# A change to a kernel

A Trainium2 kernel in raw Bass. Each change is traced through the code before it is run; then its result is given, and at the end why.

## The inputs

The reference program's inputs, by name, type and shape:

~~~text
x: float32 [3125, 256]
src: int32 [100000]
dst: int32 [100000]
edge_attr_3: float32 [100000, 3]
edge_attr_4: float32 [100000, 4]
edge_attr_8: float32 [100000, 8]
edge_weight: float32 [100000]
L0_gnn_W6: float32 [256, 256]
L0_gnn_b6: float32 [256]
L0_gnn_W7: float32 [256, 256]
L0_gnn_b7: float32 [256]
L0_gnn_Wp: float32 [256, 256]
L0_gnn_bp: float32 [256]
L1_gnn_w1_s: float32 [64, 64]
L1_gnn_w1_v: float32 [64, 64]
L1_gnn_wsc_s: float32 [64, 64]
L1_gnn_wsc_v: float32 [64, 64]
L1_gnn_w2_s: float32 [128, 64]
L1_gnn_w2_v: float32 [128, 64]
L1_gnn_fc_w1: float32 [8, 64]
L1_gnn_fc_w2: float32 [64, 64]
L1_gnn_fc_w3: float32 [64, 256]
L1_gnn_g_s: float32 [64]
L1_gnn_g_v: float32 [64]
L2_gnn_W: float32 [256, 256]
L2_gnn_a_src: float32 [8, 32]
L2_gnn_a_dst: float32 [8, 32]
L2_gnn_edge_W: float32 [256, 3]
L2_gnn_edge_b: float32 [256]
L2_gnn_bias: float32 [256]
L3_gnn_W: float32 [256, 256]
L3_gnn_b: float32 [256]
~~~

## The kernel

This version passes the check below. Parts that the changes do not touch are left out, as marked.

~~~python
from contextlib import ExitStack
import numpy as np
import concourse.bass as bass
from concourse import mybir
F32, I32, BF16 = mybir.dt.float32, mybir.dt.int32, mybir.dt.bfloat16
ALU, ACT, AX = mybir.AluOpType, mybir.ActivationFunctionType, mybir.AxisListType
def up(n, m):
    return -(-n // m) * m
P = 128
N, E, D = 3125, 100000, 256
NB = -(-N // P)
NPAD = NB * P
LAST = N - (NB - 1) * P
BJ = 16
EJ = up(-(-E // P), BJ)
EF = E - (P - 1) * EJ
PADS = EJ - EF
SUB = 32
NBD = NPAD // SUB
H, HD = 8, 32
MUL = 64
NCD = up((E + (P - 1) * -(-N // SUB)) // P, 16)
GS = 2
NUS = up((E + (GS * P - 1) * NB) // (GS * P), 16)
NCS = NUS * GS
RD, RS = 8, 16
D_IDX, D_DL, D_W, D_EA, D_ONE, D_DL32 = 0, 1, 2, 3, 6, 7
S_IDX, S_SL, S_SH, S_EA = 0, 1, 2, 6
TW = D + H
BIG = float(2.0 ** 100)
EPS0, EPS1 = 1e-12, 1e-5
class Signal:
    def __init__(self, sem):
        self.s, self.base = sem, 0
    def n(self, k):
        return self.base + k
    def over(self, k):
        self.base += k
class Slots:
    def __init__(self, sems):
        self.sems, self.base = sems, [0] * len(sems)
    def s(self, c, ring):
        return self.sems[c % ring]
    def n(self, c, ring):
        return self.base[c % ring] + 16 * (c // ring + 1)
    def over(self, items, ring):
        for c in range(items):
            self.base[c % ring] += 16
class Numbers:
    def __init__(self, eng, regs, row, top):
        self.eng, self.regs, self.row, self.top, self.first = eng, regs, row, top, None
    def at(self, i):
        if self.first != i // 16:
            self.first = i // 16
            self.eng.load(self.regs, self.row[0:1, self.first * 16:self.first * 16 + 16])
        return self.eng.snap(self.regs[i % 16], min_val=0, max_val=self.top)
def program(nc, t, out):
    with ExitStack() as ctx:
        v, a, pe, g, sp = nc.vector, nc.scalar, nc.tensor, nc.gpsimd, nc.sync
        known = {}
        def signal(name):
            if name not in known:
                known[name] = Signal(ctx.enter_context(nc.semaphore(name)))
            return known[name]
        def again(old, count):
            new = Signal(old.s)
            new.over(old.base + count)
            return new
        def slots(name, n):
            return Slots([ctx.enter_context(nc.semaphore(f"{name}{k}")) for k in range(n)])
        def dram(name, shape, dt=F32):
            return nc.dram_tensor(name, shape, dt, kind="Internal").ap()
        def sb(name, width, dt=F32, parts=P):
            return ctx.enter_context(nc.sbuf_tensor(name, [parts, width], dt))[:, :]
        ps = [ctx.enter_context(nc.psum_tensor(f"bank{i}", [P, 512], F32))[:, :] for i in range(8)]
        rec_d_dram, rec_s_dram = dram("rec_d", (P * NCD + PADS, RD)), dram("rec_s", (P * NCS + PADS, RS))
        key_dram = [dram(f"key_dram{k}", (EJ, P)) for k in range(2)]
        x_table, h6_table = dram("x_table", (NPAD, TW)), dram("h6_table", (NPAD, D))
# ... lines 79 to 84 left out
        JD, JS = up(NCD, P) // P, up(NUS, P) // P
# ... lines 86 to 104 left out
        def cut(buf, at, n, *dims):
            r = buf[:, at:at + n]
            if len(dims) == 2:
                r = r.rearrange("p (a b) -> p a b", a=dims[0])
            if len(dims) == 3:
                r = r.rearrange("p (a b c) -> p a b c", a=dims[0], b=dims[1])
            return r
        def lanes(col, n, k):
            return col.rearrange("p (n o) -> p n o", o=1).to_broadcast([col.shape[0], n, k])
        def rows(row, n, k):
            return row.rearrange("p (o k) -> p o k", o=1).to_broadcast([row.shape[0], n, k])
        def two(name):
            return t[name].rearrange("(k p) n -> p k n", p=P)
        def everywhere(name, n):
            return t[name].rearrange("(o n) -> o n", o=1).to_broadcast([P, n])
        def by_rank(table):
            rows_in = table.shape[0] - PADS
            return table[0:rows_in].rearrange("(p c) r -> p (c r)", p=P)
        v_step, a_step = signal("vector_step"), signal("scalar_step")
        def then_v(ins):
            ins.then_inc(v_step.s, 1)
            v_step.over(1)
            v.wait_ge(v_step.s, v_step.n(0))
        def then_a(ins):
            ins.then_inc(a_step.s, 1)
            a_step.over(1)
            a.wait_ge(a_step.s, a_step.n(0))
        met = signal("engines_met")
        def meet():
            for eng in (v, a, pe, g):
                eng.drain().then_inc(met.s, 1)
            for eng in (v, a, pe, g, sp):
                eng.wait_ge(met.s, met.n(4))
            met.over(4)
        def registers(eng, name):
            return [eng.alloc_register(f"{name}{i}") for i in range(16)]
        regs_v, regs_v2, regs_t = registers(v, "block_v"), registers(v, "block_v2_"), registers(pe, "block_t")
        made, number_made, consts = signal("pool_made"), signal("numbers_counted"), signal("constants")
        src_in, dst_in, w_in, prefilled = signal("src_in"), signal("dst_in"), signal("w_in"), signal("prefilled")
        attrs_in, attrs_staged = signal("attrs_in"), signal("attrs_staged")
        keys_ready, key_turned, key_kept, key_out = (signal("keys_ready"), signal("key_turned"), signal("key_kept"),
                                                     signal("key_out"))
        counted_hot, counted_used = signal("counted_hot"), signal("counted_used")
        totals, offsets_in, start_ready = signal("totals"), signal("offsets_in"), signal("start_ready")
        ranked_hot, prefix_done, prefix_kept = signal("ranked_hot"), signal("prefix_done"), signal("prefix_kept")
        lanes_turned, lanes_hot = signal("lanes_turned"), signal("lanes_hot")
        picks_done, bcast_used = signal("picks_done"), signal("bcast_used")
        rows_ready, fields_staged = signal("rows_ready"), signal("fields_staged")
        bcast_in = slots("bcast_in", 2)
        numbers_ready, numbers_out, numbers_in = signal("numbers_ready"), signal("numbers_out"), signal("numbers_in")
        scattered_s, scattered_d, deg_kept = signal("scattered_s"), signal("scattered_d"), signal("degrees_kept")
        src_i = idx_s[:, 0:EJ]
        at = [0]
        def take(width, dt=F32):
            r = big[:, at[0]:at[0] + width]
            at[0] += width
            assert at[0] <= big.shape[1]
            return r.bitcast(dt) if dt != F32 else r
        dst_i, w_raw = take(EJ, I32), take(EJ)
        key_f = [take(EJ) for _ in range(2)]
        key_lo = [take(EJ // 2, BF16) for _ in range(2)]
        key_hi = [take(EJ // 2, BF16) for _ in range(2)]
        LW, HW = BJ * P // 2, (BJ * NB + 1) // 2
        WW = (BJ * 3 * NB + 1) // 2
        hot_lo = [take(LW, BF16).rearrange("p (j k) -> p j k", j=BJ) for _ in range(2)]
        hot_hi = [take(HW, BF16)[:, 0:BJ * NB].rearrange("p (j k) -> p j k", j=BJ) for _ in range(2)]
        hot_w = [take(WW, BF16)[:, 0:BJ * 3 * NB].rearrange("p (j s k) -> p j s k", j=BJ, s=3) for _ in range(2)]
        cnt_lo = [take(LW, BF16).rearrange("p (j k) -> p j k", j=BJ) for _ in range(2)]
        cnt_hi = [take(HW, BF16)[:, 0:BJ * NB].rearrange("p (j k) -> p j k", j=BJ) for _ in range(2)]
        snap = [take((BJ + 1) * NB).rearrange("p (j k) -> p j k", j=BJ + 1) for _ in range(2)]
        row_of = [take(EJ, I32) for _ in range(2)]
        QUARTERS = 4
        EH = EJ // QUARTERS
# ... lines 178 to 180 left out
        w_part = rec_d[:, EH * 15:EH * 15 + 3 * EJ // 2].bitcast(BF16).rearrange("p (s j) -> p s j", s=3)
        stage_s = acc[:, 0:EJ * RS].rearrange("p (j r) -> p j r", r=RS)
        stage_d = x[:, 0:EJ * RD].rearrange("p (j r) -> p j r", r=RD)
        bcast = [cut(ring, k * BJ * P, BJ * P, BJ, P) for k in range(2)]
        o = 2 * BJ * P
# ... lines 186 to 199 left out
        HT = BJ // 2
        lane_hot = [cut(wts, k * HT * P, HT * P, HT, P) for k in range(2)]
        lower, left = wts[:, 2 * HT * P:2 * HT * P + P], wts[:, 0:EJ]
        ident_b = wts[:, 2 * HT * P + P:2 * HT * P + P + P // 2].bitcast(BF16)
        hot_bank = [ps[bank].bitcast(BF16) for bank in (1, 7)]
        ones, before, before32 = small[:, 0:P], small[:, P:2 * P], small[:, 2 * P:3 * P]
        iota_b = small[:, 3 * P:3 * P + P // 2].bitcast(BF16)
        o = 3 * P + P // 2
        nodes, start = small[:, o:o + NB], small[:, o + NB:o + 2 * NB]
        o += 2 * NB
        units, firsts = small[:, o:o + NBD], small[:, o + NBD:o + 2 * NBD]
        units_i = small[:, o + 2 * NBD:o + 3 * NBD].bitcast(I32)
        assert o + 3 * NBD <= small.shape[1]
        pad_s, pad_d = sl_s[:, 0:NCS], norm[:, 0:NCD]
        counted = ring[:, 0:JD * NBD]
        number_s, number_d = deg_d[:, 0:JS], deg_d[:, JS:JS + JD]
        bucket_of, bucket_i = ring[:, 1000:1000 + JD], ring[:, 1100:1100 + JD].bitcast(I32)
        bucket_i32, block_i = ring[:, 1200:1200 + JD].bitcast(I32), ring[:, 1300:1300 + JD].bitcast(I32)
        DIN = 9600
        NBATCH = EJ // BJ
        def prepare_pool():
            g.iota(iota, [[1, P]], base=0, channel_multiplier=0,
                   allow_small_or_imprecise_dtypes=True).then_inc(made.s, 1)
            g.iota(lane, [[0, 1]], base=0, channel_multiplier=1,
                   allow_small_or_imprecise_dtypes=True).then_inc(made.s, 1)
            g.memset(pad_s, 0.0).then_inc(made.s, 1)
            g.memset(pad_d, 0.0).then_inc(made.s, 1)
            g.wait_ge(made.s, 4)
            g.memset(pad_s.rearrange("p (c r) -> p c r", r=RS)[:, :, S_SL], -1.0).then_inc(made.s, 1)
            g.memset(pad_d.rearrange("p (c r) -> p c r", r=RD)[:, :, D_DL], -1.0).then_inc(made.s, 1)
            g.memset(pad_d.rearrange("p (c r) -> p c r", r=RD)[:, :, D_DL32], -1.0).then_inc(made.s, 1)
            g.iota(number_s, [[1, JS]], base=0, channel_multiplier=JS,
                   allow_small_or_imprecise_dtypes=True).then_inc(number_made.s, 1)
            g.iota(number_d, [[1, JD]], base=0, channel_multiplier=JD,
                   allow_small_or_imprecise_dtypes=True).then_inc(number_made.s, 1)
            g.wait_ge(prefilled.s, 32)
            g.wait_ge(attrs_staged.s, 4 * QUARTERS)
            g.wait_ge(fields_staged.s, 1)
            for k, (stage, table, landed) in enumerate(((stage_s, rec_s_dram, scattered_s),
                                                        (stage_d, rec_d_dram, scattered_d))):
                for j in range(EJ):
                    if j % BJ == 0:
                        g.wait_ge(rows_ready.s, k * NBATCH + j // BJ + 1)
                    g.indirect_dma_start(
                        out=table, out_offset=bass.IndirectOffsetOnAxis(ap=row_of[k][:, j:j + 1], axis=0),
                        in_=stage[:, j, :], in_offset=None).then_inc(landed.s, 16)
        def lane_rows(name, j0, nj):
            inner = 1 if len(t[name].shape) == 1 else t[name].shape[1]
            flat = t[name] if inner == 1 else t[name].rearrange("e k -> (e k)")
            whole = flat[0:127 * EJ * inner].rearrange("(p n) -> p n", p=127)[:, j0 * inner:(j0 + nj) * inner]
            last = flat[127 * EJ * inner:E * inner].rearrange("(p n) -> p n", p=1)
            parts = [(0, whole[0:112]), (112, whole[112:127])]
            if j0 < EF:
                parts.append((127, last[:, j0 * inner:min(j0 + nj, EF) * inner]))
            return parts
        def load_lanes(buf, name, j0, nj, landed):
            for p0, part in lane_rows(name, j0, nj):
                sp.dma_start(buf[p0:p0 + part.shape[0], 0:part.shape[1]], part).then_inc(landed.s, 16)
        def prepare_sync():
            sp.wait_ge(consts.s, 1)
            load_lanes(src_i, "src", 0, EJ, src_in)
            load_lanes(dst_i, "dst", 0, EJ, dst_in)
            load_lanes(w_raw, "edge_weight", 0, EJ, w_in)
            sp.wait_ge(made.s, 7)
            sp.dma_start(rec_d_dram[0:P * NCD].rearrange("(p n c) r -> p n (c r)", p=P, n=RD),
                         rows(pad_d, RD, NCD)).then_inc(prefilled.s, 16)
            sp.dma_start(rec_s_dram[0:P * NCS].rearrange("(p n c) r -> p n (c r)", p=P, n=RS),
                         rows(pad_s, RS, NCS)).then_inc(prefilled.s, 16)
            for part in range(QUARTERS):
# ... lines 269 to 289 left out
            kept = ((bucket_i[:, 0:JS], blk_s_dram, blk_s_row, P * JS), (bucket_i32, b32_dram, b32_row, P * JD),
                    (block_i, blk_d_dram, blk_d_row, P * JD))
            for n, (buf, table, row, length) in enumerate(kept):
                sp.wait_ge(numbers_ready.s, n + 1)
                sp.dma_start(table, buf).then_inc(numbers_out.s, 16)
                sp.wait_ge(numbers_out.s, 16 * (n + 1))
                sp.dma_start(row[0:1, 0:length], table.rearrange("(o p) j -> o (p j)", o=1)).then_inc(numbers_in.s, 16)
        def prepare_scalar():
            a.wait_ge(consts.s, 2)
            a.wait_ge(w_in.s, 48)
            landed = 0
            for part in range(QUARTERS):
                js = slice(part * EH, (part + 1) * EH)
                landed += 16 * 3 * (3 if part * EH < EF else 2)
                a.wait_ge(attrs_in.s, landed)
                a.copy(stage_s[:, js, S_SH:S_SH + 4], ea4_raw).then_inc(attrs_staged.s, 1)
                a.copy(stage_s[:, js, S_EA:S_EA + 8], ea8_raw).then_inc(attrs_staged.s, 1)
                a.copy(stage_d[:, js, D_EA:D_EA + 3], ea3_raw).then_inc(attrs_staged.s, 1)
                a.copy(stage_d[:, js, D_W], w_raw[:, js]).then_inc(attrs_staged.s, 1)
            for k in range(2):
                for b in range(NBATCH):
# ... lines 311 to 321 left out
        def count_tensor(k, b):
            at_b = k * NBATCH + b
            pe.wait_ge(counted_hot.s, at_b + 1)
            for q in range(BJ):
                ins = pe.matmul(ps[0][:, k * NB:(k + 1) * NB], cnt_lo[at_b % 2][:, q, :], cnt_hi[at_b % 2][:, q, :],
                                start=(b == 0 and q == 0), stop=(b == NBATCH - 1 and q == BJ - 1))
            ins.then_inc(counted_used.s, 1)
        def start_tensor(k):
            pe.wait_ge(totals.s, k + 1)
            pe.matmul(ps[0][:, 4 * NB:5 * NB], before32 if k else before, nodes, start=True, stop=True)
            if k == 0:
                pe.matmul(ps[0][:, 5 * NB:6 * NB], ones, nodes, start=True, stop=True).then_inc(offsets_in.s, 1)
            else:
                pe.matmul(ps[0][:, 5 * NB:9 * NB], ones, firsts[:, 0:4 * NB], start=True, stop=True
                          ).then_inc(offsets_in.s, 1)
            pe.wait_ge(start_ready.s, k + 1)
# ... lines 338 to 362 left out
        def pick_tensor(k, b):
            at_b = k * NBATCH + b
            pe.wait_ge(prefix_kept.s, at_b + 1)
            if at_b >= 2:
                pe.wait_ge(rows_ready.s, at_b - 1)
            for half in range(2):
                pe.wait_ge(lanes_hot.s, 2 * at_b + half + 1)
                for q in range(half * HT, (half + 1) * HT):
                    ins = pe.matmul(ps[4 + at_b % 2][:, q * NB:(q + 1) * NB], lane_hot[half][:, q - half * HT, :],
                                    snap[at_b % 2][:, q, :], start=True, stop=True)
                ins.then_inc(picks_done.s, 1)
# ... lines 374 to 393 left out
        def field(out_f, key, shift, mask):
            then_v(v.tensor_scalar(tmp_i, key, shift, mask, ALU.logical_shift_right, ALU.bitwise_and))
            then_v(v.tensor_copy(out_f, tmp_i))
        def count_vector(k, b):
            js, at_b = slice(b * BJ, (b + 1) * BJ), k * NBATCH + b
            if at_b >= 2:
                v.wait_ge(counted_used.s, at_b - 1)
            v.tensor_tensor(cnt_lo[at_b % 2], rows(iota_b, BJ, P), lanes(key_lo[k][:, js], BJ, P), ALU.is_equal)
            v.tensor_tensor(cnt_hi[at_b % 2], rows(iota_b[:, 0:NB], BJ, NB), lanes(key_hi[k][:, js], BJ, NB),
                            ALU.is_equal).then_inc(counted_hot.s, 1)
# ... lines 404 to 469 left out
        def degrees_vector(k, deg):
            then_v(v.tensor_reduce(deg[:, 0:NB], ps[6][:, k * P:k * P + 3 * NB].rearrange("p (s b) -> p b s", s=3),
                                   AX.X, ALU.add))
        def bucket_numbers(nb, j, number, ends, out_i):
            c3 = counted[:, 0:j * nb].rearrange("p (j b) -> p j b", j=j)
            then_v(v.tensor_tensor(c3, rows(ends, j, nb), lanes(number, j, nb), ALU.is_le))
            then_v(v.tensor_reduce(bucket_of[:, 0:j], c3, AX.X, ALU.add))
            return v.tensor_scalar(out_i[:, 0:j], bucket_of[:, 0:j], float(nb - 1), None, ALU.min)
        def prepare_vector():
# ... lines 479 to 481 left out
            v.drain().then_inc(consts.s, 1)
            v.memset(stage_s[:, :, 14:16], 0.0)
            v.memset(stage_d[:, :, D_ONE], 1.0)
            v.memset(ones, 1.0)
            then_v(v.memset(zeros, 0.0))
# ... lines 487 to 498 left out
            then_v(ins)
            for k, (key, landed) in enumerate(((src_i, src_in), (dst_i, dst_in))):
                v.wait_ge(landed.s, 48)
                v.tensor_copy(key_f[k], key).then_inc(keys_ready.s, 1)
                field(key_lo[k], key, 0, P - 1)
                field(key_hi[k], key, 7, (1 << 20) - 1)
            field(stage_s[:, :, S_SL], src_i, 0, P - 1)
            field(stage_d[:, :, D_DL], dst_i, 0, P - 1)
            field(stage_d[:, :, D_DL32], dst_i, 0, SUB - 1)
            v.tensor_copy(stage_s.bitcast(I32)[:, :, S_IDX], dst_i)
            v.tensor_copy(stage_d.bitcast(I32)[:, :, D_IDX], src_i)
            v.drain().then_inc(fields_staged.s, 1)
            for k in range(2):
# ... lines 512 to 548 left out
            degrees_vector(1, deg_d)
            v.drain().then_inc(deg_kept.s, 1)
        o = 0
        rec_b = cut(acc, o, 3 * P, 3, P)
# ... lines 553 to 559 left out
        RW = 16
        w_out = cut(acc, o, RW * D, RW, D)
        o += RW * D
        fc1 = cut(acc, o, 512, 4, P)
        o += 512
        fc2, fc3 = acc[:, o:o + P], acc[:, o + P:o + P + D]
        o += P + D
        assert o <= DIN
        fc_all = acc[:, o - 512 - P - D:o]
        din_t, din_row = ring[0:NB, 5200:5200 + P], acc[:, DIN:DIN + NPAD]
        fc_zeroed, fc_in, fc_scaled = signal("fc_zeroed"), signal("fc_in"), signal("fc_scaled")
        rec_b_in, w_stored = slots("rec_b_in", 3), slots("w_stored", 2)
        rec_turned, rec_kept = signal("rec_turned"), signal("rec_kept")
        first_done, first_act = signal("first_done"), signal("first_act")
        second_done, second_act = signal("second_done"), signal("second_act")
        third_done, w_kept = signal("third_done"), signal("w_kept")
        din_turned, din_ready = signal("din_turned"), signal("din_ready")
        din_out, din_in = signal("din_out"), signal("din_in")
        NG = NCS // 8
        def mlp_vector():
            v.wait_ge(scattered_s.s, 16 * EJ)
            v.memset(fc_all, 0.0).then_inc(fc_zeroed.s, 1)
            v.wait_ge(fc_in.s, 16 * 18)
            then_v(v.tensor_scalar(fc3, fc3, 0.125, None, ALU.mult))
            v.tensor_scalar(fc3[:, 2 * MUL:3 * MUL], fc3[:, 2 * MUL:3 * MUL], 0.5773502691896258, None,
                            ALU.mult).then_inc(fc_scaled.s, 1)
            v.wait_ge(din_turned.s, 1)
            v.tensor_copy(din_t, ps[4][0:NB, 0:P]).then_inc(din_ready.s, 1)
        def mlp_sync():
            sp.wait_ge(scattered_s.s, 16 * EJ)
            sp.wait_ge(fc_zeroed.s, 1)
            for k in range(8):
                sp.dma_start(fc1[k * RS + S_EA:k * RS + S_EA + 8, k // 2, (k % 2) * MUL:(k % 2) * MUL + MUL],
                             t["L1_gnn_fc_w1"]).then_inc(fc_in.s, 16)
            for k in range(2):
                sp.dma_start(fc2[k * MUL:(k + 1) * MUL, k * MUL:(k + 1) * MUL],
                             t["L1_gnn_fc_w2"]).then_inc(fc_in.s, 16)
                for to, part in enumerate((0, 2, 3, 1)):
                    sp.dma_start(fc3[k * MUL:(k + 1) * MUL, to * MUL:(to + 1) * MUL],
                                 t["L1_gnn_fc_w3"][:, part * MUL:(part + 1) * MUL]).then_inc(fc_in.s, 16)
            for n in range(NG + 2):
                if n < NG:
                    if n >= 3:
                        sp.wait_ge(rec_turned.s, n - 2)
                        sp.wait_ge(w_kept.s, 8 * (n - 2))
                    sp.dma_start(rec_b[:, n % 3, :], by_rank(rec_s_dram)[:, n * P:(n + 1) * P]
                                 ).then_inc(rec_b_in.s(n, 3), 16)
                i = n - 2
                if i >= 0:
                    sp.wait_ge(w_kept.s, 8 * (i + 1))
                    sp.dma_start(weights_dram[8 * i:8 * i + 8].rearrange("c p k -> p c k"),
                                 w_out[:, 8 * (i % 2):8 * (i % 2) + 8, :]).then_inc(w_stored.s(i, 2), 16)
            sp.wait_ge(din_ready.s, 1)
            sp.dma_start(din_dram, din_t).then_inc(din_out.s, 16)
            sp.wait_ge(din_out.s, 16)
            sp.dma_start(din_row, din_dram.rearrange("(o b) p -> o (b p)", o=1).to_broadcast([P, NPAD])
                         ).then_inc(din_in.s, 16)
        def mlp_tensor():
            pe.wait_ge(deg_kept.s, 1)
            pe.wait_ge(fc_scaled.s, 1)
            for n in range(8 * NG + 14):
# ... lines 621 to 646 left out
                if 0 <= c < NCS:
# ... lines 648 to 653 left out
                    pe.matmul(ps[5 + c % 3][:, 0:D], h2[half, i % 2, (k // 2) * P:(k // 2) * P + P],
                              fc3[half, :], start=True, stop=True).then_inc(third_done.s, 1)
            pe.wait_ge(deg_kept.s, 1)
            pe.wait_ge(second_act.s, NG)
            pe.transpose(ps[4][0:NB, 0:P], deg_d[:, 0:NB], ident).then_inc(din_turned.s, 1)
        def mlp_scalar():
            for n in range(8 * NG + 14):
                c = n - 5
                if c >= 0 and c % 8 == 0 and c // 8 < NG:
                    i = c // 8
                    a.wait_ge(rec_turned.s, i + 1)
                    if i >= 2:
                        a.wait_ge(first_done.s, i - 1)
                    a.copy(rec_t[:, i % 2, :], ps[0][:, 0:P]).then_inc(rec_kept.s, 1)
                c = n - 7
                if c >= 0 and c % 8 == 0 and c // 8 < NG:
                    i = c // 8
                    a.wait_ge(first_done.s, i + 1)
                    if i >= 2:
                        a.wait_ge(second_done.s, i - 1)
                    a.activation(h1[:, i % 2, :], ps[1], ACT.Silu, scale=float(1.0 / np.sqrt(8.0))
                                 ).then_inc(first_act.s, 1)
                c = n - 10
                if c >= 0 and c % 8 == 0 and c // 8 < NG:
                    i = c // 8
                    a.wait_ge(second_done.s, i + 1)
                    if i >= 2:
                        a.wait_ge(third_done.s, 8 * (i - 1))
                    a.activation(h2[:, i % 2, :], ps[4], ACT.Silu, scale=0.125).then_inc(second_act.s, 1)
                c = n - 14
                if 0 <= c < NCS:
                    i, k = c // 8, c % 8
                    a.wait_ge(third_done.s, c + 1)
                    if k == 0:
                        a.wait_ge(rec_b_in.s(i, 3), rec_b_in.n(i, 3))
                        if i >= 2:
                            a.wait_ge(w_stored.s(i, 2), w_stored.n(i, 2) - 16)
                    a.mul(w_out[:, c % RW, 0:2 * MUL], ps[5 + c % 3][:, 0:2 * MUL],
                          rec_b[:, i % 3, k * RS + S_SH:k * RS + S_SH + 1])
                    a.copy(w_out[:, c % RW, 2 * MUL:D], ps[5 + c % 3][:, 2 * MUL:D]).then_inc(w_kept.s, 1)
        prepare_pool()
        prepare_sync()
        prepare_scalar()
        prepare_tensor()
        prepare_vector()
        mlp_vector()
        mlp_sync()
        mlp_tensor()
        mlp_scalar()
        v.wait_ge(w_stored.s(NG - 2, 2), w_stored.n(NG - 2, 2))
        v.wait_ge(w_stored.s(NG - 1, 2), w_stored.n(NG - 1, 2))
        v.wait_ge(scattered_d.s, 16 * EJ)
        v.wait_ge(numbers_in.s, 48)
        meet()
        table_out, col_turned, col_kept = signal("table_out"), signal("col_turned"), signal("col_kept")
        col_product, col_ended = signal("col_product"), signal("col_ended")
        var_ready, root_ready = signal("var_ready"), signal("root_ready")
        table_ready, weights_in = signal("table_ready"), signal("weights_in")
        stats = ring[:, 5000:5000 + NB * 6].rearrange("p (b s) -> p b s", s=6)
        mv = ring[:, 5200:5200 + NB * 2].rearrange("p (b s) -> p b s", s=2)
        rstd = ring[:, 5300:5300 + NB]
        def root_scalar(buf):
            a.wait_ge(var_ready.s, var_ready.n(1))
            a.activation(buf, buf, ACT.Sqrt).then_inc(root_ready.s, 1)
            var_ready.over(1)
        def reciprocal_of_root(buf):
            v.wait_ge(root_ready.s, root_ready.n(1))
            root_ready.over(1)
            then_v(v.reciprocal(buf, buf))
        def layernorm_vector():
            for b in range(NB):
                ins = v.bn_stats(stats[:, b, :], x3[:, b, :])
            then_v(ins)
# ... lines 727 to 734 left out
            return ins
        def write_table(table, view):
            sp.wait_ge(table_ready.s, table_ready.n(1))
            sp.dma_start(table.rearrange("(b p) k -> p b k", p=P), view).then_inc(table_out.s, 16)
            table_ready.over(1)
            table_out.over(16)
        def load(buf, src):
            sp.dma_start(buf, src).then_inc(weights_in.s, 16)
            weights_in.over(16)
# ... lines 744 to 761 left out
        def linear_keep(b):
            a.wait_ge(col_turned.s, col_turned.n(b + 1))
            if b >= 4:
                a.wait_ge(col_product.s, col_product.n(b - 3))
            a.copy(turned[:, b % 4, :], ps[b % 4][:, 0:D]).then_inc(col_kept.s, 1)
        def linear_scalar():
            for b in range(NB):
                linear_keep(b)
        def linear_over():
            for s in (col_turned, col_kept, col_product, col_ended):
                s.over(NB)
        def relu_bias_vector(view, bias):
            for b in range(NB):
                v.wait_ge(col_product.s, col_product.n(b + 1))
                v.tensor_tensor(view[:, b, :], ps[4 + b % 4][:, 0:D], bias, ALU.add).then_inc(col_ended.s, 1)
                v.wait_ge(col_ended.s, col_ended.n(b + 1))
                ins = v.tensor_scalar(view[:, b, :], view[:, b, :], 0.0, None, ALU.max)
            return ins
        x_zeroed, x_in, rec_in = signal("x_zeroed"), signal("x_in"), signal("rec_in")
        hot_made, din_picked, normed = signal("hot_made"), signal("din_picked"), signal("normed")
        norm_squared, norm_rooted = signal("norm_squared"), signal("norm_rooted")
        weighed, summed, added = signal("weighed"), signal("summed"), signal("added")
        RG = 24
        gathered = slots("gathered", RG)
        w6, w7, wp = (cut(wts, k * 512, 512, 2, D) for k in range(3))
        b6, b7, bp = (wts[:, 1536 + k * D:1536 + (k + 1) * D] for k in range(3))
        staged = cut(big, 0, NB * TW, NB, TW)
        acc0 = cut(acc, 0, NB * D, NB, D)
        xg = cut(big, NB * TW, RG * TW, RG, TW)
        onehot = cut(ring, 0, 1024, 8, P)
        dst_hot = [cut(ring, 1024 * (1 + k), 1024, 8, P) for k in range(3)]
        picked = cut(ring, 4096, 8 * P, 8, P)
        din_e, root = small[:, 0:8], small[:, 16:32]
        def first_sync():
            load(w6, two("L0_gnn_W6"))
            load(w7, two("L0_gnn_W7"))
            load(wp, two("L0_gnn_Wp"))
            load(b6, everywhere("L0_gnn_b6", D))
            load(b7, everywhere("L0_gnn_b7", D))
            load(bp, everywhere("L0_gnn_bp", D))
            sp.dma_start(rec_d, by_rank(rec_d_dram)).then_inc(rec_in.s, 16)
            sp.wait_ge(x_zeroed.s, 1)
            sp.dma_start(x3[:, 0:NB - 1, :],
# ... lines 805 to 807 left out
        def first_pool():
            g.wait_ge(table_out.s, table_out.n(0))
            g.wait_ge(rec_in.s, 16)
            for c in range(NCD):
                if c >= RG:
                    g.wait_ge(summed.s, summed.n(c - RG + 1))
                g.indirect_dma_start(
                    out=xg[:, c % RG, :], out_offset=None, in_=x_table,
                    in_offset=bass.IndirectOffsetOnAxis(ap=recd3i[:, c, D_IDX:D_IDX + 1], axis=0)
                ).then_inc(gathered.s(c, RG), 16)
        def first_vector():
            v.memset(x, 0.0).then_inc(x_zeroed.s, 1)
# ... lines 820 to 827 left out
            for n in range(NCD + 16):
# ... lines 829 to 836 left out
                if 0 <= c < NCD:
# ... lines 838 to 844 left out
                    if c % 8 == 7:
# ... lines 846 to 848 left out
                        for k in range(8 * i, 8 * i + 8):
                            v.wait_ge(gathered.s(k, RG), gathered.n(k, RG))
                        r0, at8 = (8 * i) % RG, root[:, 8 * (i % 2):8 * (i % 2) + 8]
                        then_v(v.tensor_tensor(at8, xg[:, r0:r0 + 8, D], din_e, ALU.mult))
                        v.tensor_scalar(at8, at8, EPS0, None, ALU.add).then_inc(norm_squared.s, 1)
# ... lines 854 to 883 left out
        def first_tensor():
            for c in range(NCD):
                pe.wait_ge(gathered.s(c, RG), gathered.n(c, RG))
                pe.wait_ge(weighed.s, weighed.n(c + 1))
                if c >= 8:
                    pe.wait_ge(added.s, added.n(c - 7))
                pe.matmul(ps[c % 8][:, 0:D], onehot[:, c % 8, :], xg[:, c % RG, 0:D],
                          start=True, stop=True).then_inc(summed.s, 1)
        first_sync()
# ... lines 893 to 895 left out
        first_tensor()
        gathered.over(NCD, RG)
        weighed.over(NCD)
        summed.over(NCD)
# ... lines 900 to 902 left out
        def h6_vector():
            v.wait_ge(weights_in.s, weights_in.n(0))
            relu_bias_vector(h6, b6).then_inc(table_ready.s, 1)
# ... lines 906 to 914 left out
        hot4 = cut(ring, R2 * D, 512, 4, P)
        def gather_pool(slot, table, index, count, ring_len):
            g.wait_ge(table_out.s, table_out.n(0))
            for c in range(count):
                if c >= ring_len:
                    g.wait_ge(summed.s, summed.n(c - ring_len + 1))
                g.indirect_dma_start(
                    out=slot[:, c % ring_len, :], out_offset=None, in_=table,
                    in_offset=bass.IndirectOffsetOnAxis(ap=index(c), axis=0)).then_inc(gathered.s(c, ring_len), 16)
        def second_vector():
            then_v(v.memset(acc0, 0.0))
# ... lines 926 to 939 left out
        def second_tensor():
            for c in range(NCD):
                pe.wait_ge(gathered.s(c, R2), gathered.n(c, R2))
                pe.wait_ge(weighed.s, weighed.n(c + 1))
                if c >= 8:
                    pe.wait_ge(added.s, added.n(c - 7))
                pe.matmul(ps[c % 8][:, 0:D], hot4[:, c % 4, :], hg[:, c % R2, :],
                          start=True, stop=True).then_inc(summed.s, 1)
        gather_pool(hg, h6_table, lambda c: recd3i[:, c, D_IDX:D_IDX + 1], NCD, R2)
        second_vector()
        second_tensor()
        gathered.over(NCD, R2)
        weighed.over(NCD)
        summed.over(NCD)
# ... lines 954 to 961 left out
        def residual_vector():
            for b in range(NB):
                v.wait_ge(col_product.s, col_product.n(b + 1))
                v.tensor_tensor(x3[:, b, :], x3[:, b, :], ps[4 + b % 4][:, 0:D], ALU.add).then_inc(col_ended.s, 1)
                v.wait_ge(col_ended.s, col_ended.n(b + 1))
                ins = v.tensor_tensor(x3[:, b, :], x3[:, b, :], bp, ALU.add)
            then_v(ins)
# ... lines 969 to 984 left out
        def vector_parts(bank, b):
            for q in range(4):
                part = x3[:, b, 0:MUL] if q == 0 else x3[:, b, MUL + q - 1:4 * MUL:3]
                ins = pe.transpose(bank[0:MUL, q * P:(q + 1) * P], part, ident)
            return ins
        def parts_product(bank, at0, cols, weights):
            for q in range(4):
                w = weights[:, 0:MUL] if q == 0 else weights[:, MUL:2 * MUL]
                ins = pe.matmul(bank[:, at0 + q * MUL:at0 + (q + 1) * MUL], cols[0:MUL, q * P:(q + 1) * P], w,
                                start=True, stop=True)
            return ins
        def y_sync():
            sp.dma_start(big[:, 0:NCS * RS], by_rank(rec_s_dram)).then_inc(rec_in.s, 16)
            load(w1[:, 0:MUL], t["L1_gnn_w1_s"])
            load(w1[:, MUL:2 * MUL], t["L1_gnn_w1_v"])
            load(wsc[:, 0:MUL], t["L1_gnn_wsc_s"])
            load(wsc[:, MUL:2 * MUL], t["L1_gnn_wsc_v"])
            load(w2[:, 0:MUL], t["L1_gnn_w2_s"])
            load(w2[:, MUL:2 * MUL], t["L1_gnn_w2_v"])
            load(gain_s, everywhere("L1_gnn_g_s", MUL))
            load(gain_v, everywhere("L1_gnn_g_v", MUL))
            write_table(y_table, acc1[:, :, 0:D])
# ... lines 1007 to 1019 left out
        def y_scalar():
            for b in range(NB):
                a.wait_ge(col_turned.s, col_turned.n(b + 1))
                if b >= 2:
                    a.wait_ge(col_product.s, col_product.n(b - 1))
                a.copy(turned1[0:MUL, b % 2, :], ps[b % 2][0:MUL, :]).then_inc(col_kept.s, 1)
        def y_vector():
            v.wait_ge(rec_in.s, 32)
            v.tensor_copy(idx_s, recs3.bitcast(I32)[:, :, S_IDX])
            then_v(v.tensor_copy(sl_s, recs3[:, :, S_SL]))
            v.tensor_scalar(neg_sl, sl_s, -1.0, None, ALU.mult).then_inc(keys_kept.s, 1)
            for b in range(NB):
                v.wait_ge(col_product.s, col_product.n(b + 1))
                ins = v.tensor_scalar(acc1[:, b, 0:D], ps[2 + b % 2][:, 0:D], 0.125, None, ALU.mult)
                ins.then_inc(col_ended.s, 1)
            v.wait_ge(col_ended.s, col_ended.n(NB))
            v.drain().then_inc(table_ready.s, 1)
            v.wait_ge(weights_in.s, weights_in.n(0))
# ... lines 1038 to 1044 left out
        RY = 7
# ... lines 1046 to 1054 left out
        assert o <= ring.shape[1]
        w_rows_in = slots("w_rows_in", W1)
        oh1 = [cut(wts, 1408 + 512 * k, 512, 4, P) for k in range(2)]
        scaled_y, reduced, dotted = signal("scaled_y"), signal("reduced"), signal("dotted")
        mixed, mids_v, mids_g = signal("mixed"), signal("mids_v"), signal("mids_g")
        def third_sync():
            for c in range(NCS):
                if c >= W1:
                    sp.wait_ge(mixed.s, c - W1 + 1)
                sp.dma_start(w_rows[:, c % W1, :], weights_dram[c]).then_inc(w_rows_in.s(c, W1), 16)
        def vector_part(eng, c):
            m = mid[:, c % 2, :]
            vec = m[:, 0:3 * P].rearrange("p (d s u) -> p d s u", d=3, s=2)
            return eng.tensor_tensor(vec[:, :, 0, :], rows(m[:, 512:576], 3, MUL),
                                     lanes(recs3[:, c, S_SH + 1:S_SH + 4], 3, MUL), ALU.mult)
        def third_pool():
            for n in range(NCS + 6):
                if n < NCS:
                    if n >= RY:
                        g.wait_ge(mixed.s, n - RY + 1)
                    g.indirect_dma_start(
                        out=yg[:, n % RY, MUL:], out_offset=None, in_=y_table,
                        in_offset=bass.IndirectOffsetOnAxis(ap=idx_s[:, n:n + 1], axis=0)
                    ).then_inc(gathered.s(n, RY), 16)
                c = n - 6
                if c >= 0 and c % 2:
# ... lines 1081 to 1084 left out
        def third_scalar():
            a.wait_ge(keys_kept.s, 1)
            for n in range(NCS + 7):
                c = n - 7
                if c >= 0:
                    y = yg[:, c % RY, MUL:]
                    a.wait_ge(gathered.s(c, RY), gathered.n(c, RY))
                    if c >= 2:
                        a.wait_ge(reduced.s, c - 1)
# ... lines 1094 to 1261 left out
        def attention_tensor():
            pe.wait_ge(weights_in.s, weights_in.n(0))
            for ki in range(2):
                for ko in range(2):
                    ins = pe.transpose(ps[4 + ki][:, ko * P:(ko + 1) * P], w_att[:, ko, ki * P:(ki + 1) * P], ident)
            ins.then_inc(att_turned.s, 1)
            pe.wait_ge(att_kept.s, 1)
            linear_tensor(x3, w_att_t)
        def attention_scalar():
            for n in range(NB + 3):
                if n < NB:
                    linear_keep(n)
                b = n - 3
                if b >= 0:
                    a.wait_ge(col_product.s, col_product.n(b + 1))
                    if b >= 1:
                        a.wait_ge(col_ended.s, col_ended.n(b))
                    a.copy(hsrc[:, b, 0:D], ps[4 + b % 4][:, 0:D])
                    a.copy(hdst[:, b, 0:D], ps[4 + b % 4][:, 0:D]).then_inc(heads_kept.s, 1)
# ... lines 1281 to 1325 left out
        RB = 16
# ... lines 1327 to 1334 left out
        def logits_sync():
            for c in range(NCD):
                sp.wait_ge(gathered.s(c, R3), gathered.n(c, R3))
                sp.dma_start(rows_spill[c], ag[:, c % R3, 0:D]).then_inc(spill.s(c, R3), 16)
        def masked_part(eng, c):
            k = c % 4
            return eng.tensor_tensor(spread[:, k, :].rearrange("p (h n) -> p h n", h=H), rows(miss[:, k, :], H, SUB),
                                     lanes(alpha[:, c, :], H, SUB), ALU.add)
        def logits_pool():
            for n in range(NCD + 11):
                if n < NCD:
# ... lines 1346 to 1348 left out
                    g.indirect_dma_start(
                        out=ag[:, n % R3, :], out_offset=None, in_=att_table,
                        in_offset=bass.IndirectOffsetOnAxis(ap=recd3i[:, n, D_IDX:D_IDX + 1], axis=0)
                    ).then_inc(gathered.s(n, R3), 16)
                c = n - 11
                if c >= 0 and c % 4 == 3:
# ... lines 1355 to 1360 left out
        def one_hots_scalar(i, hot):
            for k in range(4):
                ins = a.activation(hot[:, k, :], iota, ACT.Abs, bias=neg_dl[:, 4 * i + k:4 * i + k + 1])
            then_a(ins)
            a.activation(hot, hot, ACT.Relu, bias=1.0, scale=-1.0).then_inc(hot_made.s, 1)
        def keep_turned_hots(i):
            a.copy(oh2_t[:, 4 * (i % 2):4 * (i % 2) + 4, :].rearrange("p k e -> p (k e)"),
                   ps[0]).then_inc(turned_kept.s, 1)
# ... lines 1369 to 1395 left out
        def turn_hots(i, hot):
            for k in range(4):
                ins = pe.transpose(ps[0][:, k * P:(k + 1) * P], hot[:, k, :], ident)
            ins.then_inc(hot_turned.s, 1)
# ... lines 1400 to 1440 left out
        def logits_vector():
            blk = Numbers(v, regs_v, b32_row, NBD - 1)
            for n in range(NCD + 21):
                c = n - 9
                if 0 <= c < NCD:
                    hd = ps[1 + c % 3]
                    v.wait_ge(heads_done.s, heads_done.n(c + 1))
                    v.wait_ge(enc_kept.s, c + 1)
                    v.wait_ge(gathered.s(c, R3), gathered.n(c, R3))
                    if c >= 2:
                        v.wait_ge(reduced_heads.s, c - 1)
# ... lines 1452 to 1528 left out
        def sums_sync():
            for c in range(NCD):
                if c >= RB:
                    sent = msgs_g if c % 2 else msgs_v
                    sp.wait_ge(sent.s, sent.n((c - RB) // 2 + 1))
                sp.dma_start(hs[:, c % RB, :], rows_spill[c]).then_inc(spill.s(c, RB), 16)
        def weighted_rows(eng, c):
            eng.wait_ge(exps.s, exps.n(c // 4 + 1))
            eng.wait_ge(spill.s(c, RB), spill.n(c, RB))
            if c >= 8:
                eng.wait_ge(summed.s, summed.n(c - 7))
            return eng.tensor_tensor(msg[:, c % 8, 0:D].rearrange("p (h d) -> p h d", h=H),
                                     hs[:, c % RB, :].rearrange("p (h d) -> p h d", h=H),
                                     lanes(msg[:, c % 8, D:TW], H, HD), ALU.mult)
        def sums_pool():
            for c in range(1, NCD, 2):
                weighted_rows(g, c).then_inc(msgs_g.s, 1)
# ... lines 1546 to 1635 left out
        def attention_end_vector():
            then_v(v.tensor_scalar(den, hsrc[:, :, D:TW], 1e-10, None, ALU.max))
            then_v(v.reciprocal(den, den))
            for b in range(NB):
                o2 = hsrc[:, b, 0:D]
                v.tensor_tensor(o2.rearrange("p (h d) -> p h d", h=H), o2.rearrange("p (h d) -> p h d", h=H),
                                lanes(den[:, b, :], H, HD), ALU.mult)
                then_v(v.tensor_tensor(x3[:, b, :], x3[:, b, :], bias, ALU.add))
                ins = v.tensor_tensor(x3[:, b, :], x3[:, b, :], o2, ALU.add)
            then_v(ins)
            layernorm_vector()
# ... lines 1647 to 1656 left out
        def scaled_vector():
            v.tensor_scalar(dinv, deg_d[:, NB:2 * NB], 1.0, None, ALU.add).then_inc(var_ready.s, 1)
            reciprocal_of_root(dinv)
            v.wait_ge(weights_in.s, weights_in.n(0))
            for b in range(NB):
                v.wait_ge(col_product.s, col_product.n(b + 1))
                v.tensor_tensor(scaled[:, b, :], ps[4 + b % 4][:, 0:D], b3, ALU.add).then_inc(col_ended.s, 1)
                v.wait_ge(col_ended.s, col_ended.n(b + 1))
                ins = v.tensor_scalar(scaled[:, b, :], scaled[:, b, :], dinv[:, b:b + 1], None, ALU.mult)
            ins.then_inc(table_ready.s, 1)
            then_v(v.memset(acc0, 0.0))
# ... lines 1668 to 1683 left out
        def fourth_tensor():
            for c in range(NCS):
                u = c // GS
                pe.wait_ge(hot_made.s, hot_made.n(c + 1))
                pe.wait_ge(gathered.s(c, R4), gathered.n(c, R4))
                if c % GS == 0 and u >= 4:
                    pe.wait_ge(added.s, added.n(u - 3))
                pe.matmul(ps[4 + u % 4][:, 0:D], oh4[:, c % 4, :], sg[:, c % R4, :],
                          start=(c % GS == 0), stop=(c % GS == GS - 1)).then_inc(summed.s, 1)
        def end_vector():
            v.wait_ge(added.s, added.n(NUS))
            for b in range(NB):
                then_v(v.tensor_tensor(acc0[:, b, :], acc0[:, b, :], scaled[:, b, :], ALU.add))
                ins = v.scalar_tensor_tensor(out=x3[:, b, :], in0=acc0[:, b, :], scalar=dinv[:, b:b + 1],
                                             in1=x3[:, b, :], op0=ALU.mult, op1=ALU.add)
            then_v(ins)
            layernorm_vector()
            v.drain().then_inc(table_ready.s, 1)
        def end_sync():
            sp.wait_ge(table_ready.s, table_ready.n(1))
            sp.dma_start(out[0:(NB - 1) * P, :].rearrange("(b p) k -> p b k", p=P),
                         x3[:, 0:NB - 1, :]).then_inc(stored.s, 16)
            sp.dma_start(out[(NB - 1) * P:N, :], x3[0:LAST, NB - 1, :]).then_inc(stored.s, 16)
            sp.wait_ge(stored.s, 32)
# ... lines 1708 to 1725 left out
        for eng in (v, a, pe, g):
            eng.wait_ge(stored.s, 32)
class Marks(dict):
    pass
_INS = ['x', 'src', 'dst', 'edge_attr_3', 'edge_attr_4', 'edge_attr_8', 'edge_weight', 'L0_gnn_W6', 'L0_gnn_b6',
# ... lines 1731 to 1734 left out
def kernel(**inputs):
# ... lines 1736 to 1739 left out
    for name in _INS:
        arr = np.ascontiguousarray(inputs[name])
        arrays[f"in_{name}"] = arr
        tensors[name] = nc.dram_tensor(f"in_{name}", arr.shape, mybir.dt.from_np(arr.dtype), kind="ExternalInput").ap()
    result = nc.dram_tensor("result", (N, D), F32, kind="ExternalOutput").ap()
# ... lines 1745 to 1748 left out
~~~

## The check

Each version is built for the chip and then run in the instruction-level simulator with its race detector on. The run must end, and the outputs must be finite and agree with the reference within bounds. A version can fail by a data race, a semaphore race, a deadlock, NaN or inf, wrong values, a read of memory that it has not written, or a refusal by the build. The simulator fills memory that was never written with NaN and refuses most reads of bytes that still belong to an earlier tile.

## Change 1, to the kernel above

~~~diff
--- before.py
+++ after.py
@@ -217,6 +217,7 @@
         bucket_i32, block_i = ring[:, 1200:1200 + JD].bitcast(I32), ring[:, 1300:1300 + JD].bitcast(I32)
         DIN = 9600
         NBATCH = EJ // BJ
+        AHEAD = 4
         def prepare_pool():
             g.iota(iota, [[1, P]], base=0, channel_multiplier=0,
                    allow_small_or_imprecise_dtypes=True).then_inc(made.s, 1)
@@ -240,6 +241,8 @@
                 for j in range(EJ):
                     if j % BJ == 0:
                         g.wait_ge(rows_ready.s, k * NBATCH + j // BJ + 1)
+                    if j >= AHEAD:
+                        g.wait_ge(landed.s, 16 * (j - AHEAD + 1))
                     g.indirect_dma_start(
                         out=table, out_offset=bass.IndirectOffsetOnAxis(ap=row_of[k][:, j:j + 1], axis=0),
                         in_=stage[:, j, :], in_offset=None).then_inc(landed.s, 16)
~~~

### Trace

1. Hunk 1 adds the Python constant `AHEAD = 4` and touches no buffer. Hunk 2 adds, inside `for j in range(EJ)` of `prepare_pool`, `g.wait_ge(landed.s, 16 * (j - AHEAD + 1))` for j >= 4. Here `landed` is `scattered_s` for k = 0 and `scattered_d` for k = 1. No tile, bank, shape or index changes.

2. Sizes. ceil(100000/128) = 782, so `EJ` = 784, `NBATCH` = 49, `EF` = 100000 - 127*784 = 432 and `PADS` = 352. Each k issues 784 scatters, each with `.then_inc(landed.s, 16)`, so each semaphore ends at 12544.

3. Is `AHEAD` already used for something else? The printed code has no other use of the name, and it is read only inside `prepare_pool`, which is called after the assignment. Nothing there.

4. Can the new wait ask for too much? At j = 4 it asks for 16, with scatters 0 to 3 issued, which bring 64. At j = 400 it asks for 6352, with 6400 issued. At j = 783 it asks for 12480, with 12528 issued. Every threshold is covered by DMAs already issued on the same queue, for both k, since each k has its own semaphore starting at 0.

5. Could it close a cycle with other engines? At j % 16 == 0 the queue waits for `rows_ready` first, then for its own earlier scatters. Those scatters need only `row_of[k]`, `stage` and the table, already gated by `rows_ready`, `attrs_staged`, `fields_staged` and `prefilled`. They wait on no later engine instruction. `rows_ready` comes from lines left out of `rows_vector`, but the printed consumers of `scattered_s` start after the preparation phase. No deadlock follows from the added wait.

6. Is the data still right? Sources and destinations are the same; the wait only delays issue. `mlp_vector` and `mlp_sync` still wait for `16 * EJ` on `scattered_s`, and the end waits for `16 * EJ` on `scattered_d`. Those are full totals, which only all 784 completions can reach. The values are unaffected, and `range(EJ)` leaves the number of increments alone.

7. Which increments can meet the new wait? At j = 4, the Pool queue waits for `landed >= 16` while scatters 0, 1, 2 and 3 are all in flight on the same semaphore. No earlier wait separates them: j = 0 waits only on `rows_ready`, and j = 1 to 3 wait on nothing. The Trainium skill's DMA page states that a DMA's 16 is made of separate +1 posts by engines that finish independently, and that with two DMAs in flight on one semaphore a wait for 16*(k+1) can pass before DMA k has fully landed. So 16 may be eight posts of scatter 0 and eight of scatter 1, or all those of scatter 3.

8. Does issue from one queue order them? The same page says that two DMAs through the same engine are not ordered in completion and that nothing orders DMAs across the 16 engines. So issue order on `g` does not make scatter 0 the one that satisfies the wait.

9. Does it clear up in steady state? At j = 5 the wait is for 32, with up to five scatters issued. At j = 400 scatters 0 to 399 can supply 6400 and the threshold is 6352, so up to 48 posts may be missing, spread over any DMAs still outstanding. Every trip from j = 4 to 783 has the ambiguity, in both k, because the wait always stops 48 short of the issued total.

10. Does another printed wait show the same partial form? `numbers_out` waits at `16 * (n + 1)`, but only after one DMA each time, so all issued posts are required. `prefilled` at 32, `src_in` at 48 and `fc_in` at 16*18 are full totals. The rings of gathers use `Slots`, one semaphore per slot, so each threshold names one DMA. The `attrs_in` waits depend on sync lines left out and are not touched. The new wait is of another kind from the printed ones.

11. Is the ambiguity harmless because no buffer is reused after it? The bytes are safe, as step 6 shows. The check, however, counts a wait that different increments can meet as a fault in itself, and that is met at the first added wait whatever the data does.

12. Weighing: no deadlock, wrong value or data race follows from the printed lines. The one fault is the partial threshold on a semaphore shared by four in-flight scatters, first at j = 4 of k = 0. The forecast is a report of a semaphore race on `scattered_s`; the remaining doubt is whether the detector objects where no data depends on the wait.

Verdict before the run: it fails with a semaphore race (chance of passing: 12 in 100).

### Result

The version failed with a semaphore race.

~~~text
SemaphoreRace: Pool (I-77) waits for semaphore $135 scattered_s >= 16, which can be met by Pool (I-65) (incremented it to 16) and also by Pool (I-74) (incremented it to 64): on hardware the wait may pass after either.
~~~

## Why change 1 failed

Another version passed the same check. Against the failing version (the hunks that bear on the fault; 5 others are left out):

~~~diff
--- before.py
+++ after.py
@@ -152,7 +152,15 @@
         rows_ready, fields_staged = signal("rows_ready"), signal("fields_staged")
         bcast_in = slots("bcast_in", 2)
         numbers_ready, numbers_out, numbers_in = signal("numbers_ready"), signal("numbers_out"), signal("numbers_in")
-        scattered_s, scattered_d, deg_kept = signal("scattered_s"), signal("scattered_d"), signal("degrees_kept")
+        deg_kept = signal("degrees_kept")
+        AHEAD = 4
+        RG = 24
+        gathered = slots("gathered", RG)
+        scattered = gathered
+        def wait_scattered(eng, orders):
+            last = orders * EJ - 1
+            for n in range(last - AHEAD + 1, last + 1):
+                eng.wait_ge(scattered.s(n, AHEAD), scattered.n(n, AHEAD))
         src_i = idx_s[:, 0:EJ]
         at = [0]
         def take(width, dt=F32):
@@ -236,16 +243,16 @@
             g.wait_ge(prefilled.s, 32)
             g.wait_ge(attrs_staged.s, 4 * QUARTERS)
             g.wait_ge(fields_staged.s, 1)
-            for k, (stage, table, landed) in enumerate(((stage_s, rec_s_dram, scattered_s),
-                                                        (stage_d, rec_d_dram, scattered_d))):
+            for k, (stage, table) in enumerate(((stage_s, rec_s_dram), (stage_d, rec_d_dram))):
                 for j in range(EJ):
                     if j % BJ == 0:
                         g.wait_ge(rows_ready.s, k * NBATCH + j // BJ + 1)
-                    if j >= AHEAD:
-                        g.wait_ge(landed.s, 16 * (j - AHEAD + 1))
+                    n = k * EJ + j
+                    if n >= AHEAD:
+                        g.wait_ge(scattered.s(n, AHEAD), scattered.n(n - AHEAD, AHEAD))
                     g.indirect_dma_start(
                         out=table, out_offset=bass.IndirectOffsetOnAxis(ap=row_of[k][:, j:j + 1], axis=0),
-                        in_=stage[:, j, :], in_offset=None).then_inc(landed.s, 16)
+                        in_=stage[:, j, :], in_offset=None).then_inc(scattered.s(n, AHEAD), 16)
         def lane_rows(name, j0, nj):
             inner = 1 if len(t[name].shape) == 1 else t[name].shape[1]
             flat = t[name] if inner == 1 else t[name].rearrange("e k -> (e k)")
~~~

The cause is `g.wait_ge(landed.s, 16 * (j - AHEAD + 1))`. At k = 0, j = 4 it asks `scattered_s` for 16. By then scatters j = 0 to 3 are all issued with `.then_inc(landed.s, 16)` and no wait on a completion between them. Together they bring 64, which matches the message: I-65 raised the count to 16, I-74 to 64, and either can meet the wait of I-77. Every later trip also asks for 48 less than has been issued.

The deciding rule is in the message and on the Trainium skill's DMA page: with several DMAs in flight on one semaphore, a partial count does not say which has landed.

The repair gives each of four slots a semaphore, `scattered.s(n, AHEAD)`, and waits for `scattered.n(n - AHEAD, AHEAD)` before incrementing it again. At n = 4, slot 0 must show 16, which only scatter 0 supplies. This is a cure, not a silencing.

On a chip the wait could pass early, but it protects no bytes: the first kernel issued the same scatters without it, and the readers wait for `16 * EJ`. Only the limit of four in flight would be lost (not run).

The trace in hindsight. The forecast was right. Step 7 decided it: four scatters in flight and a wait for 16 on their shared semaphore. Step 9's shortfall recounts correctly: 16 * j issued, less 16 * (j - 3), is 48 on every trip. The figures at j = 400 (6352 against 6400) and j = 783 (12480 against 12528) also hold.

Step 5 touched left-out lines of `rows_vector`, but the finding did not rest on them. The result settles the doubt left in step 12: the detector objects to the ambiguous wait even where no data depends on it.

To carry over. When a throttling wait is added to a stream of DMAs that share one semaphore, compare its threshold with the total already issued. If it is lower and an increment it does not count is ordered neither after the wait nor after the increments it counts, different increments can meet it, so give each in-flight slot its own semaphore or wait for the total already issued.
